# A change to a kernel

A Trainium2 kernel in Tile. Each change is traced through the code before it is run; then its result is given, and at the end why.

## The reference

~~~python
import numpy as np
import jax
import jax.numpy as jnp
def _softmax(x, axis=-1):
    return jax.nn.softmax(x, axis=axis)
def _gelu(x):
    return jax.nn.gelu(x, approximate=True)
def _silu(x):
    return jax.nn.silu(x)
def _sigmoid(x):
    return jax.nn.sigmoid(x)
def _layernorm(x, axis=-1, eps=1e-05):
    m = jnp.mean(x, axis=axis, keepdims=True)
    v = jnp.var(x, axis=axis, keepdims=True)
    return (x - m) / jnp.sqrt(v + eps)
def _scatter_add(tgt, idx, src, axis=0):
    return tgt.at[idx].add(src)
def _segment_sum(src, seg, n):
    return jax.ops.segment_sum(src, seg, n)
kernel_name = 'mk_gnn_preln_d1_gnn_r8_e6f850'
def setup_inputs(seed: int=0):
    np.random.seed(seed)
    _w = jnp.asarray
    def _rec_inputs():
        import jax
        import jax.numpy as jnp
        _gk = jax.random.key(seed)
        x = -0.000202 + 1 * jax.random.normal(jax.random.fold_in(_gk, 1), (12500, 128), jnp.float32)
        _s = jax.random.randint(jax.random.fold_in(_gk, 2), (200000,), 0, 12500, jnp.int32)
        _d = jax.random.randint(jax.random.fold_in(_gk, 3), (200000,), 0, 12500, jnp.int32)
        _loop = jnp.arange(12500, dtype=jnp.int32)
        src = jnp.concatenate([_s, _d, _loop])
        dst = jnp.concatenate([_d, _s, _loop])
        _o = jnp.argsort(dst, stable=True)
        src = src[_o]
        dst = dst[_o]
        edge_attr_20 = -8.62073e-06 + 0.999901 * jax.random.normal(jax.random.fold_in(_gk, 12), (412500, 20), jnp.float32)
        edge_weight = jax.random.uniform(jax.random.fold_in(_gk, 13), (412500,), jnp.float32, 0.0, 0.999999)
        return (x, src, dst, edge_attr_20, edge_weight)
    x, src, dst, edge_attr_20, edge_weight = _rec_inputs()
    def _L0_gnn_setup():
        import jax, jax.numpy as jnp
        import numpy as np
        N_ATOMS = 6250
        N_EDGES = 200000
        N_ATOM_BASIS = 128
        N_RBF = 20
        N_FILTERS = 128
        LOG2 = 0.6931471805599453
        def ssp(x):
            return jax.nn.softplus(x) - LOG2
        key = jax.random.key(seed)
        ks = jax.random.split(key, 16)
        x = jax.random.normal(ks[0], (N_ATOMS, N_ATOM_BASIS), dtype=jnp.float32)
        f_ij = jax.random.normal(ks[1], (N_EDGES, N_RBF), dtype=jnp.float32)
        rcut_ij = jax.random.uniform(ks[2], (N_EDGES,), dtype=jnp.float32)
        idx_i = jnp.sort(jax.random.randint(ks[3], (N_EDGES,), 0, N_ATOMS))
        idx_j = jax.random.randint(ks[4], (N_EDGES,), 0, N_ATOMS)
        s = lambda fi: 1.0 / np.sqrt(fi)
        W_in2f = jax.random.normal(ks[5], (N_ATOM_BASIS, N_FILTERS), dtype=jnp.float32) * s(N_ATOM_BASIS)
        W_f1 = jax.random.normal(ks[6], (N_RBF, N_FILTERS), dtype=jnp.float32) * s(N_RBF)
        b_f1 = jnp.zeros((N_FILTERS,), dtype=jnp.float32)
        W_f2 = jax.random.normal(ks[7], (N_FILTERS, N_FILTERS), dtype=jnp.float32) * s(N_FILTERS)
        b_f2 = jnp.zeros((N_FILTERS,), dtype=jnp.float32)
        W_o1 = jax.random.normal(ks[8], (N_FILTERS, N_ATOM_BASIS), dtype=jnp.float32) * s(N_FILTERS)
        b_o1 = jnp.zeros((N_ATOM_BASIS,), dtype=jnp.float32)
        W_o2 = jax.random.normal(ks[9], (N_ATOM_BASIS, N_ATOM_BASIS), dtype=jnp.float32) * s(N_ATOM_BASIS)
        b_o2 = jnp.zeros((N_ATOM_BASIS,), dtype=jnp.float32)
        return {'x': x, 'f_ij': f_ij, 'rcut_ij': rcut_ij, 'idx_i': idx_i, 'idx_j': idx_j, 'W_in2f': W_in2f, 'W_f1': W_f1, 'b_f1': b_f1, 'W_f2': W_f2, 'b_f2': b_f2, 'W_o1': W_o1, 'b_o1': b_o1, 'W_o2': W_o2, 'b_o2': b_o2}
    _L0_gnn_all = _L0_gnn_setup()
    _L0_gnn_in = {k: v for k, v in _L0_gnn_all.items() if k in ('W_in2f', 'W_f1', 'b_f1', 'W_f2', 'b_f2', 'W_o1', 'b_o1', 'W_o2', 'b_o2')}
    del _L0_gnn_all
    return {'x': x, 'src': src, 'dst': dst, 'edge_attr_20': edge_attr_20, 'edge_weight': edge_weight, 'L0_gnn_W_in2f': _L0_gnn_in['W_in2f'], 'L0_gnn_W_f1': _L0_gnn_in['W_f1'], 'L0_gnn_b_f1': _L0_gnn_in['b_f1'], 'L0_gnn_W_f2': _L0_gnn_in['W_f2'], 'L0_gnn_b_f2': _L0_gnn_in['b_f2'], 'L0_gnn_W_o1': _L0_gnn_in['W_o1'], 'L0_gnn_b_o1': _L0_gnn_in['b_o1'], 'L0_gnn_W_o2': _L0_gnn_in['W_o2'], 'L0_gnn_b_o2': _L0_gnn_in['b_o2']}
def reference(x, src, dst, edge_attr_20, edge_weight, L0_gnn_W_in2f, L0_gnn_W_f1, L0_gnn_b_f1, L0_gnn_W_f2, L0_gnn_b_f2, L0_gnn_W_o1, L0_gnn_b_o1, L0_gnn_W_o2, L0_gnn_b_o2):
    import jax
    import jax.numpy as jnp
    def _L0_gnn_ref(x, f_ij, rcut_ij, idx_i, idx_j, W_in2f, W_f1, b_f1, W_f2, b_f2, W_o1, b_o1, W_o2, b_o2):
        import jax, jax.numpy as jnp
        import numpy as np
        N_ATOMS = 6250
        N_EDGES = 200000
        N_ATOM_BASIS = 128
        N_RBF = 20
        N_FILTERS = 128
        LOG2 = 0.6931471805599453
        def ssp(x):
            return jax.nn.softplus(x) - LOG2
        h = x @ W_in2f
        Wij = ssp(f_ij @ W_f1 + b_f1) @ W_f2 + b_f2
        Wij = Wij * rcut_ij[:, None]
        x_ij = h[idx_j] * Wij
        agg = jax.ops.segment_sum(x_ij, idx_i, num_segments=h.shape[0])
        out = ssp(agg @ W_o1 + b_o1) @ W_o2 + b_o2
        return out
    h = jnp.maximum(_layernorm(x, axis=-1), 0.0)
    x = x + _L0_gnn_ref(h, edge_attr_20, edge_weight, src, dst, L0_gnn_W_in2f, L0_gnn_W_f1, L0_gnn_b_f1, L0_gnn_W_f2, L0_gnn_b_f2, L0_gnn_W_o1, L0_gnn_b_o1, L0_gnn_W_o2, L0_gnn_b_o2)
    return x
~~~

## The kernel

This version passes the check below. Parts that the changes do not touch are left out, as marked.

~~~python
from contextlib import ExitStack
import concourse.bass as bass
import concourse.tile as tile
from concourse import mybir
from concourse.ap import dram_disjoint_views
from concourse.masks import make_identity
from concourse._compat import with_exitstack
F32 = mybir.dt.float32
BF16 = mybir.dt.bfloat16
I32 = mybir.dt.int32
AF = mybir.ActivationFunctionType
ALU = mybir.AluOpType
PSUM = bass.MemoryType.PSUM
P = 128
TG = 16
# ... lines 16 to 22 stand in the diff
BIG = float(1 << 20)
EPS = 1e-5
XT = 14
def ceil_div(a, b):
    return -(-a // b)
@with_exitstack
def gnn_kernel(
    ctx: ExitStack,
    tc: tile.TileContext,
    x: bass.AP,
    src_t: bass.AP,
    dst_t: bass.AP,
    dst_g: bass.AP,
    rcut_t: bass.AP,
    f_t: bass.AP,
    w_in2f: bass.AP,
    w_f1: bass.AP,
    b_f1: bass.AP,
    w_f2: bass.AP,
    b_f2: bass.AP,
    w_o1: bass.AP,
    b_o1: bass.AP,
    w_o2: bass.AP,
    b_o2: bass.AP,
    out: bass.AP,
    n_edges: int,
):
    nc = tc.nc
    N, D = x.shape
    NG, _, RBF, _ = f_t.shape
    NT = NG * TG
    assert D == P and src_t.shape == (P, NT)
    NTILE = ceil_div(N, P)
    SUMT = ceil_div(N + P, P)
    parts = next(n for n in range(3, SUMT + 1) if SUMT % n == 0)
    const = ctx.enter_context(tc.tile_pool(name="const", bufs=1))
    NBLK = NTILE
    QB = QT * NBLK
    assert sum(SEGS) == NG
    NCH = ceil_div(n_edges, CH)
    class Segment:
        def __init__(self, k):
            self.g0 = sum(SEGS[:k])
            self.c0 = self.g0 * NCHUNK
# ... lines 67 to 75 stand in the diff
            self.low_last = low(mean * (N % P or P) / P)
            self.table = tc.dram_tile([QB * self.cap, RW], F32, name=f"slots{k}")
            self.views = dram_disjoint_views(self.table[:, :], VIEWS)
    ident = const.tile([P, P], F32, name="ident")
    make_identity(nc, ident)
    before = const.tile([P, P], F32, name="before")
    nc.gpsimd.memset(before, 1.0)
    nc.gpsimd.affine_select(out=before, in_=before, compare_op=ALU.is_ge, fill=0.0, base=-1,
                            pattern=[[-1, P]], channel_multiplier=1)
    spare = const.tile([P, 1], F32, name="spare")
    nc.gpsimd.iota(spare, pattern=[[1, 1]], base=N, channel_multiplier=1,
                   allow_small_or_imprecise_dtypes=True)
    half = const.tile([P, 1], F32, name="half")
    nc.vector.memset(half, 0.5)
    eps = const.tile([P, 1], F32, name="eps")
    nc.vector.memset(eps, EPS)
    def load(ap, shape, name):
        t = const.tile(shape, F32, name=name)
        nc.sync.dma_start(t, ap)
        return t
    win = load(w_in2f, [P, P], "win")
    wf2 = load(w_f2, [P, P], "wf2")
    wo1 = load(w_o1, [P, P], "wo1")
    wo2 = load(w_o2, [P, P], "wo2")
    bf1 = load(b_f1[:, None], [P, 1], "bf1")
    bo1 = load(b_o1[:, None], [P, 1], "bo1")
    bf2 = load(b_f2[None, :].to_broadcast([P, P]), [P, P], "bf2")
    bo2 = load(b_o2[None, :].to_broadcast([P, P]), [P, P], "bo2")
    wf1 = const.tile([P, P], F32, name="wf1")
    for j in range(NCHUNK):
        nc.sync.dma_start(wf1[32 * j:32 * j + RBF, :], w_f1)
    def spread(t, n):
        return t[:, None, :].to_broadcast([t.shape[0], n, P])
    prow = const.tile([P, CH], BF16, name="prow")
    nc.gpsimd.iota(prow, pattern=[[0, CH]], base=0, channel_multiplier=1,
                   allow_small_or_imprecise_dtypes=True)
    ones = const.tile([P, 1], F32, name="ones")
    nc.vector.memset(ones, 1.0)
    h3 = tc.dram_tile([(NTILE + 1) * P, 3 * P], BF16, name="h3")
    rel_d = tc.dram_tile([NG, TG * P], BF16, name="rel_d")
    first = const.tile([1, NG], I32, name="first")
    nc.sync.dma_start(first, dst_g[:, 0:1].rearrange("g o -> o g"))
    flag = const.tile([1, 1], I32, name="flag")
    after = const.tile([P, P], BF16, name="after")
    nc.gpsimd.memset(after, 1.0)
    nc.gpsimd.affine_select(out=after, in_=after, compare_op=ALU.is_ge, fill=0.0, base=-1,
                            pattern=[[1, P]], channel_multiplier=-1)
    nc.vector.scalar_tensor_tensor(after, ident, BIG, after, op0=ALU.mult, op1=ALU.add)
    less = const.tile([P, P], BF16, name="less")
    nc.vector.tensor_scalar(less, after, -1.0, None, op0=ALU.mult)
    ones_b = const.tile([P, P], BF16, name="ones_b")
# ... lines 127 to 148 stand in the diff
    bad = const.tile([1, 3 * len(SEGS) + 1], F32, name="bad")
    nc.vector.memset(bad, 0.0)
    sums = tc.dram_tile([SUMT * P, P], F32, name="sums")
    segs = [Segment(k) for k in range(len(SEGS))]
    with tc.tile_pool(name="rel", bufs=2) as relp, tc.tile_pool(
        name="rel_ps", bufs=1, space=PSUM
    ) as rel_ps:
        out_of = relp.tile([P, 4], F32, name="out_of", bufs=1)
        nc.vector.memset(out_of, 0.0)
        for k, g0 in enumerate(range(0, NG, P)):
            n = min(P, NG - g0)
            dg = relp.tile([P, TG * P], I32, name="dg")
# ... lines 161 to 163 left out
            rel = relp.tile([P, TG * P], BF16, name="rel")
            nc.vector.tensor_scalar(rel[:n, :], dg[:n, :], d0[:n, :], None, op0=ALU.subtract)
            nc.scalar.dma_start(rel_d[g0:g0 + n, :], rel[:n, :])
            ends = relp.tile([P, 2], F32, name="ends")
            nc.vector.tensor_reduce(ends[:n, 0:1], rel[:n, :], axis=mybir.AxisListType.X, op=ALU.max)
            nc.vector.tensor_reduce(ends[:n, 1:2], rel[:n, :], axis=mybir.AxisListType.X, op=ALU.min)
            nc.vector.tensor_scalar(out_of[:n, 2 * k:2 * k + 1], ends[:n, 0:1], float(P), None,
# ... lines 171 to 173 left out
        worst = relp.tile([P, 1], F32, name="worst", bufs=1)
# ... lines 175 to 177 left out
        nc.vector.tensor_copy(bad[:, 3 * len(SEGS):], nbad)
    with tc.tile_pool(name="ln", bufs=2) as ln, tc.tile_pool(
        name="ln_ps", bufs=2, space=PSUM
    ) as ln_ps:
        for c0 in range(0, NTILE, XT):
            n = min(XT, NTILE - c0)
            full = min(n, N // P - c0)
            xb = ln.tile([P, XT, P], F32, name="xb")
            if full < n:
                nc.vector.memset(xb[:, full:n, :], 0.0)
                nc.sync.dma_start(xb[:N % P, full, :], x[(c0 + full) * P:N, :])
            if full:
                nc.sync.dma_start(
                    xb[:, :full, :],
                    x[c0 * P:(c0 + full) * P, :].rearrange("(c p) f -> p c f", p=P),
# ... lines 193 to 207 left out
            nc.vector.scalar_tensor_tensor(rs[:, :n], r2[:, :n], 1.5, rs[:, :n],
                                           op0=ALU.add, op1=ALU.mult)
            hb = ln.tile([P, XT, 3, P], BF16, name="hb")
            for q in range(0, n, QT):
                m = min(QT, n - q)
                xps = ln_ps.tile([P, QT, P], F32, name="xps")
                for i in range(q, q + m):
                    nc.vector.tensor_scalar(xb[:, i, :], xb[:, i, :], mv[:, i, 0:1], rs[:, i:i + 1],
                                            op0=ALU.subtract, op1=ALU.mult)
# ... lines 217 to 222 left out
                nc.scalar.activation(hb[:, q:q + m, 0, :], hps[:, :m, :], AF.Copy)
                left = ln.tile([P, QT, P], F32, name="left")
                nc.vector.tensor_sub(left[:, :m, :], hps[:, :m, :], hb[:, q:q + m, 0, :])
                nc.scalar.activation(hb[:, q:q + m, 1, :], left[:, :m, :], AF.Copy)
                nc.vector.tensor_sub(hb[:, q:q + m, 2, :], left[:, :m, :], hb[:, q:q + m, 1, :])
            nc.sync.dma_start(
                h3[c0 * P:(c0 + n) * P, :].rearrange("(c p) f -> p c f", p=P),
# ... lines 230 to 233 left out
        nc.sync.dma_start(h3[NTILE * P:, :], none)
    tc.keep_in_program_order(nc.scalar.preload_act_table_set("natural_log_exp_and_others"))
    def softplus_parts(a, r, z, bias):
        nc.scalar.activation(a, z, AF.Abs, bias=bias)
        nc.scalar.activation(r, z, AF.Relu, bias=bias)
    def softplus_end(a, r):
        nc.scalar.activation(a, a, AF.Exp, scale=-1.0)
        nc.scalar.activation(a, a, AF.Ln, bias=half, scale=0.5)
        nc.vector.tensor_add(r, r, a)
    def finish(t0, n, sT, edge, quad, psum):
        n0 = t0 * P
        full = min(n, N // P - t0)
        rest = N - n0 - full * P if full < n else 0
        xo = quad.tile([P, QT, P], F32, name="xo")
        pieces = []
        if full:
            pieces.append((P, slice(0, full), slice(n0, n0 + full * P)))
        if rest:
# ... lines 252 to 261 stand in the diff
        softplus_end(a_n, r_n)
        v = psum.tile([P, QT, P], F32, name="v_out", tag="v")
        for i in range(n):
            nc.tensor.matmul(v[:, i, :], r[:, i, :], wo2, start=True, stop=True)
        for p, cs, rows in pieces:
            xi = xo[:p, cs, :]
            nc.vector.tensor_add(xi, xi, spread(bo2[:p, :], xi.shape[1]))
            nc.vector.tensor_add(xi, xi, v[:p, cs, :])
            nc.sync.dma_start(out[rows, :].rearrange("(c p) f -> p c f", p=p), xi)
    def anyway(edge, quad, psum):
        none = edge.tile([P, SUMT // parts * P], F32, name="none", bufs=1)
# ... lines 273 to 276 left out
        with tc.For_i(0, NG, 1) as g:
            f = edge.tile([P, CH], F32, name="f")
            for j in range(NCHUNK):
                nc.sync.dma_start(f[32 * j:32 * j + RBF, :],
                                  f_t[bass.ds(g, 1), j].rearrange("b k n -> k (b n)"))
            ends = []
            for name, t in (("src", src_t), ("dst", dst_t)):
                e = edge.tile([P, TG], I32, name=name)
                nc.sync.dma_start(e, t[:, bass.ds(g * TG, TG)])
                ends.append(e)
            rcut = edge.tile([P, TG], F32, name="rcut")
            nc.sync.dma_start(rcut, rcut_t[:, bass.ds(g * TG, TG)])
            src = edge.tile([P, TG], F32, name="src_f")
            nc.vector.tensor_copy(src, ends[0])
# ... lines 291 to 297 stand in the diff
            softplus_end(a, r)
            count = edge.tile([P, TG], F32, name="count")
            other = edge.tile([P, TG], F32, name="other")
            row = edge.tile([P, TG], I32, name="row")
            for t in range(TG):
                c, i = divmod(t, QT)
                nodes = psum.tile([P, P], F32, name="nodes")
                nc.tensor.transpose(nodes, src[:, t:t + 1].to_broadcast([P, P]), ident)
                same = quad.tile([P, P], F32, name="same")
                nc.vector.tensor_scalar(same, nodes, src[:, t:t + 1], rcut[:, t:t + 1],
                                        op0=ALU.is_equal, op1=ALU.mult)
                mark = quad.tile([P, P], F32, name="mark")
                nc.vector.scalar_tensor_tensor(mark, nodes, src[:, t:t + 1], before,
                                               op0=ALU.is_equal, op1=ALU.mult,
                                               accum_out=count[:, t:t + 1])
                one = slice(t, t + 1)
                nc.vector.tensor_scalar(other[:, one], src[:, one], -1.0, spare,
                                        op0=ALU.mult, op1=ALU.add)
                nc.vector.scalar_tensor_tensor(other[:, one], count[:, one], 0.0, other[:, one],
                                               op0=ALU.is_gt, op1=ALU.mult)
                nc.vector.tensor_add(row[:, one], other[:, one], src[:, one])
                near = quad.tile([P, 3, P], BF16, name="near")
                nc.gpsimd.indirect_dma_start(
                    out=near.rearrange("p k f -> p (k f)"), out_offset=None, in_=h3[:, :],
                    in_offset=bass.IndirectOffsetOnAxis(ap=ends[1][:, one], axis=0))
                v = psum.tile([P, P], F32, name="v")
                nc.tensor.matmul(v, r[:, c, i * P:(i + 1) * P], wf2, start=True, stop=True)
                hg = quad.tile([P, P], F32, name="hg")
                nc.vector.tensor_add(hg, near[:, 1, :], near[:, 2, :])
                nc.vector.tensor_add(hg, hg, near[:, 0, :])
                m = quad.tile([P, P], F32, name="m")
                nc.vector.tensor_add(m, v, bf2)
                nc.vector.tensor_mul(m, m, hg)
                acc = psum.tile([P, P], F32, name="acc")
                nc.tensor.matmul(acc, same, m, start=True, stop=True)
                o = quad.tile([P, P], F32, name="o")
                nc.scalar.activation(o, acc, AF.Copy)
                nc.gpsimd.indirect_dma_start(
                    out=sums[:, :], out_offset=bass.IndirectOffsetOnAxis(ap=row[:, one], axis=0),
                    in_=o, in_offset=None, compute_op=ALU.add)
        for t0 in range(0, NTILE, QT):
            n = min(QT, NTILE - t0)
            o = quad.tile([P, QT, P], F32, name="s_out")
            nc.sync.dma_start(o[:, :n, :], sums[t0 * P:(t0 + n) * P, :].rearrange("(c p) f -> p c f", p=P))
            tps = psum.tile([P, QT, P], F32, name="t_out", tag="nodes")
            for i in range(n):
                nc.tensor.transpose(tps[:, i, :], o[:, i, :], ident)
            sT = quad.tile([P, QT, P], F32, name="sT")
            nc.scalar.activation(sT[:, :n, :], tps[:, :n, :], AF.Copy)
# ... lines 347 to 353 stand in the diff
        SB = 8
        kept = {}
# ... lines 356 to 361 stand in the diff
            def put(b, e, low, high):
                for r in range(low, high, ZR):
                    n = min(ZR, high - r) * RW
                    todo.append((v[b:e, :, r * RW:r * RW + n],
                                 zero[:e - b, None, :n].to_broadcast([e - b, QT, n])))
            put(0, NBLK, seg.low, seg.cap)
            put(NBLK - 1, NBLK, seg.low_last, seg.low)
            return todo
        class Group:
            def __init__(self, g):
                self.g = g
                self.seg = next(s for s in segs if s.g0 * NCHUNK <= g * NCHUNK < s.c1)
                self.n = min(NCHUNK, NCH - g * NCHUNK)
                if g % NB == 0:
                    f = edge.tile([P, NB, CH], F32, name="f")
                    for j in range(NCHUNK):
                        nc.sync.dma_start(f[32 * j:32 * j + RBF, :, :],
# ... lines 379 to 393 stand in the diff
                    src_i = edge.tile([P, SB * TG], I32, name="src_i")
# ... lines 395 to 433 stand in the diff
                    for t in range(QT):
                        nc.vector.tensor_scalar(at, pcol[:NBLK, :], float(QT * seg.cap),
                                                float(t * seg.cap), op0=ALU.mult, op1=ALU.add)
                        nc.vector.tensor_scalar(begin[:, t * NBLK:(t + 1) * NBLK],
                                                ident[:NBLK, :NBLK], at, None, op0=ALU.mult)
                    nc.tensor.matmul(free, ones_f[:NBLK, :], begin, start=True, stop=False,
                                     skip_group_check=True)
                    kept["begin"] = state.tile([1, QB], F32, name="begin_row")
# ... lines 442 to 458 stand in the diff
                    nc.tensor.matmul(free, m, kept["inb"], start=False, stop=False,
                                     skip_group_check=True)
            def count(self):
                used = state.tile([1, QT, NBLK], F32, name="used")
                nc.vector.tensor_sub(used.rearrange("p t b -> p (t b)"), free[0:1, :],
                                     kept["begin"])
                ext = state.tile([1, 3], F32, name="ext")
                k = 3 * segs.index(self.seg)
                X = mybir.AxisListType.XY
                nc.vector.tensor_reduce(ext[:, 0:1], used, axis=X, op=ALU.max)
                nc.vector.tensor_reduce(ext[:, 1:2], used[:, :, :NBLK - 1], axis=X, op=ALU.min)
                nc.vector.tensor_reduce(ext[:, 2:3], used[:, :, NBLK - 1:], axis=X, op=ALU.min)
                for i, (op, limit) in enumerate(((ALU.is_gt, self.seg.cap),
                                                 (ALU.is_lt, self.seg.low),
# ... lines 473 to 499 stand in the diff
                    j = c * QT + i
                    nc.gpsimd.indirect_dma_start(
                        out=views[j % VIEWS],
                        out_offset=bass.IndirectOffsetOnAxis(ap=self.slot[:, j:j + 1], axis=0),
# ... lines 504 to 572 stand in the diff
    missed = nc.values_load(flag[0:1, 0:1], min_val=0, max_val=P)
# ... lines 574 to 580 stand in the diff
    import numpy as np
    import concourse.bacc as bacc
    from concourse.bass_utils import run_bass_kernel_spmd
    x = np.ascontiguousarray(inputs["x"])
    edge_attr = np.asarray(inputs["edge_attr_20"])
    n_edges, n_rbf = edge_attr.shape
    size = TG * P
    pad = -n_edges % size
# ... lines 589 to 591 left out
    def by_partition(a):
        return np.ascontiguousarray(a.reshape(-1, P).T)
    dst = np.pad(np.asarray(inputs["dst"]), (0, pad), mode="edge")
    f_t = np.pad(edge_attr, ((0, pad), (0, 0)))
    f_t = f_t.reshape(-1, NCHUNK, CH, n_rbf).transpose(0, 1, 3, 2)
# ... lines 597 to 607 left out
    args = [
        nc.dram_tensor(f"in_{k}", a.shape, mybir.dt.from_np(a.dtype), kind="ExternalInput").ap()
        for k, a in arrays.items()
    ]
    args.append(nc.dram_tensor("out_0", x.shape, F32, kind="ExternalOutput").ap())
# ... lines 613 to 616 left out
~~~

## The check

Each version is built for the chip and then run in the instruction-level simulator with its race detector on. The run must end, and the outputs must be finite and agree with the reference within bounds. A version can fail by a data race, a semaphore race, a deadlock, NaN or inf, wrong values, a read of memory that it has not written, or a refusal by the build. The simulator fills memory that was never written with NaN and refuses most reads of bytes that still belong to an earlier tile. Tile gives a tile its slot at its first write; tiles of one tag take their slots in the order in which the code first writes them, while other ready work may be reordered; a deadlock over slots is found when the kernel is built.

## Change 1, to the kernel above

~~~diff
--- before.py
+++ after.py
@@ -16,7 +16,7 @@
 CH = 512
 NCHUNK = TG * P // CH
 QT = CH // P
-SEGS = (66, 66, 54, 16)
+SEGS = (66, 62, 40, 22, 12)
 RW = P + 1
 VIEWS = 16
 ZR = 16
@@ -67,9 +67,8 @@
             self.c1 = min((self.g0 + SEGS[k]) * NCHUNK, NCH)
             mean = SEGS[k] * TG * P / QT * P / N
             spare = QT * TG / 2 * (1 - SEGS[k] / NG)
-            self.cap = ceil_div(mean + spare + 4 * mean ** 0.5, P // QT) * (P // QT)
-            self.cap = int(self.cap)
-            self.T = self.cap * QT // P
+            self.T = 2 * int(ceil_div(mean + spare + 4 * mean ** 0.5, 2 * P // QT))
+            self.cap = self.T * P // QT
             def low(m):
                 return max(0, int(m - spare / 2 - 5 * m ** 0.5)) // ZR * ZR
             self.low = low(mean)
@@ -127,22 +126,25 @@
     nc.vector.memset(ones_b, 1.0)
     ones_f = const.tile([P, P], F32, name="ones_f")
     nc.vector.memset(ones_f, 1.0)
-    blocks = const.tile([P, NBLK], BF16, name="blocks")
-    nc.gpsimd.iota(blocks, pattern=[[1, NBLK]], base=0, channel_multiplier=0,
-                   allow_small_or_imprecise_dtypes=True)
     places = const.tile([P, P], F32, name="places")
     nc.gpsimd.iota(places, pattern=[[1, P]], base=0, channel_multiplier=0,
                    allow_small_or_imprecise_dtypes=True)
     pcol = const.tile([P, 1], F32, name="pcol")
     nc.gpsimd.iota(pcol, pattern=[[0, 1]], base=0, channel_multiplier=1,
                    allow_small_or_imprecise_dtypes=True)
+    nbf1 = const.tile([P, 1], F32, name="nbf1")
+    nc.vector.tensor_scalar(nbf1, bf1, -1.0, None, op0=ALU.mult)
     bf2_p = const.tile([3, P], BF16, name="bf2_p")
     left = const.tile([1, P], F32, name="bf2_left")
+    with tc.tile_pool(name="bias_ps", bufs=1, space=PSUM) as bias_ps:
+        b12 = bias_ps.tile([1, P], F32, name="b12")
+        nc.tensor.matmul(b12, bf1, wf2, start=True, stop=True)
+        nc.vector.tensor_add(left, b12, bf2[0:1, :])
     for k in range(3):
         part = const.tile([1, P], BF16, name=f"bf2_{k}")
-        nc.vector.tensor_copy(part, left if k else bf2[0:1, :])
+        nc.vector.tensor_copy(part, left)
         if k < 2:
-            nc.vector.tensor_sub(left, left if k else bf2[0:1, :], part)
+            nc.vector.tensor_sub(left, left, part)
         nc.sync.dma_start(bf2_p[k:k + 1, :], part)
     zero = const.tile([P, ZR * RW], F32, name="zero")
     nc.gpsimd.memset(zero, 0.0)
@@ -252,10 +254,10 @@
             pieces.append((rest, slice(full, n), slice(n0 + full * P, N)))
         for p, cs, rows in pieces:
             nc.scalar.dma_start(xo[:p, cs, :], x[rows, :].rearrange("(c p) f -> p c f", p=p))
-        z = psum.tile([P, 2, CH], F32, name="z_out", tag="z", bufs=1)[:, 0, :n * P]
+        z = psum.tile([P, 2, CH], F32, name="z_out", tag="z")[:, 0, :n * P]
         nc.tensor.matmul(z, wo1, sT, start=True, stop=True)
-        a = edge.tile([P, QT, P], F32, name="a_out", tag="a")
-        r = edge.tile([P, QT, P], F32, name="r_out", tag="r")
+        a = edge.tile([P, QT, P], F32, name="a_out")
+        r = edge.tile([P, QT, P], F32, name="r_out")
         a_n = a[:, :n, :].rearrange("p c f -> p (c f)")
         r_n = r[:, :n, :].rearrange("p c f -> p (c f)")
         softplus_parts(a_n, r_n, z, bo1)
@@ -291,7 +293,7 @@
             a = edge.tile([P, NCHUNK, CH], F32, name="a")
             r = edge.tile([P, NCHUNK, CH], F32, name="r")
             for c in range(NCHUNK):
-                z = psum.tile([P, 2, CH], F32, name="z", bufs=1)[:, 0, :]
+                z = psum.tile([P, 2, CH], F32, name="z")[:, 0, :]
                 nc.tensor.matmul(z, wf1[32 * c:32 * c + RBF, :], f[32 * c:32 * c + RBF, :],
                                  start=True, stop=True)
                 softplus_parts(a[:, c, :], r[:, c, :], z, bf1)
@@ -347,7 +349,7 @@
             finish(t0, n, sT[:, :n, :].rearrange("p c f -> p (c f)"), edge, quad, psum)
     with tc.tile_pool(name="edge", bufs=2) as edge, tc.tile_pool(
         name="quad", bufs=3
-    ) as quad, tc.tile_pool(name="psum", bufs=2, space=PSUM) as psum, tc.tile_pool(
+    ) as quad, tc.tile_pool(name="psum", bufs=1, space=PSUM) as psum, tc.tile_pool(
         name="state", bufs=1
     ) as state, tc.tile_pool(name="state_ps", bufs=1, space=PSUM) as state_ps:
         NB = 2
@@ -356,6 +358,8 @@
         agg = state.tile([P, NBLK, P], F32, name="agg")
         free = state_ps.tile([P, CH], F32, name="free")[:, :QB]
         free_v = free.rearrange("p (t b) -> p t b", b=NBLK)
+        count_ps = state_ps.tile([P, P], F32, name="count_ps")
+        nc.scalar.activation(count_ps, places, AF.Copy)
         def clear(seg):
             v = seg.table[:, :].rearrange("(b t c) f -> b t (c f)", t=QT, c=seg.cap)
             todo = []
@@ -379,15 +383,11 @@
                                           f_t[g:g + NB, j].rearrange("b k n -> k b n"))
                     kept["f"] = f
                 self.f = kept["f"][:, g % NB, :]
-                self.rel = edge.tile([P, TG * P], BF16, name="rel")
+                self.rel = edge.tile([P, TG * P], BF16, name="rel", bufs=4)
                 nc.sync.dma_start(self.rel, rel_d[g:g + 1, :].to_broadcast([P, TG * P]))
-                self.near = edge.tile([P, 3, P], BF16, name="near")
-                with ExitStack() as order:
-                    if "near" in kept:
-                        order.enter_context(tc.issue_after(kept["near"]))
-                    start = nc.sync.value_load(first[0:1, g:g + 1], min_val=0, max_val=N - 1)
-                kept["near"] = nc.sync.dma_start(self.near.rearrange("p k f -> p (k f)"),
-                                                 h3[bass.ds(start, P), :]).ins
+                self.near = edge.tile([P, 3, P], BF16, name="near", bufs=4)
+                start = nc.sync.value_load(first[0:1, g:g + 1], min_val=0, max_val=N - 1)
+                nc.sync.dma_start(self.near.rearrange("p k f -> p (k f)"), h3[bass.ds(start, P), :])
                 if g % SB == 0:
                     w = min(SB, NG - g) * TG
                     cols = slice(g * TG, g * TG + w)
@@ -395,39 +395,55 @@
                     nc.sync.dma_start(src_i[:, :w], src_t[:, cols])
                     rcut = edge.tile([P, SB * TG], F32, name="rcut")
                     nc.sync.dma_start(rcut[:, :w], rcut_t[:, cols])
+                    kept["cols"] = [w, src_i, rcut]
+                self.cols = kept["cols"]
+                self.at = slice(g % SB * TG, (g % SB + 1) * TG)
+                self.inb = {}
+                self.pair = {}
+            def columns(self):
+                if len(self.cols) == 3:
+                    w, src_i, _ = self.cols
                     part = edge.tile([P, SB * TG], I32, name="part")
                     nc.vector.tensor_scalar(part[:, :w], src_i[:, :w], 7, None,
                                             op0=ALU.logical_shift_right)
-                    blk = edge.tile([P, SB * TG], BF16, name="blk")
+                    blk = edge.tile([P, SB * TG], F32, name="blk")
                     nc.vector.tensor_copy(blk[:, :w], part[:, :w])
                     nc.vector.tensor_scalar(src_i[:, :w], src_i[:, :w], P - 1, None,
                                             op0=ALU.bitwise_and)
                     place = edge.tile([P, SB * TG], F32, name="place")
                     nc.vector.tensor_copy(place[:, :w], src_i[:, :w])
-                    kept["cols"] = rcut, blk, place
-                cols = slice(g % SB * TG, (g % SB + 1) * TG)
-                self.rcut, self.blk, self.place = (t[:, cols] for t in kept["cols"])
-                self.a = edge.tile([P, NCHUNK, CH], F32, name="a")
-                self.r = edge.tile([P, NCHUNK, CH], F32, name="r")
-                self.inb = edge.tile([P, TG, NBLK], BF16, name="inb")
-                self.top = edge.tile([P, TG], F32, name="top")
-                self.slot = edge.tile([P, TG], I32, name="slot")
+                    self.cols += [blk, place]
+                self.rcut, self.blk, self.place = (t[:, self.at] for t in self.cols[2:])
             def hidden(self, c):
-                z = psum.tile([P, 2, CH], F32, name="z", bufs=1)
+                z = psum.tile([P, 2, CH], F32, name="z")
                 for k in range(2):
                     rows = slice(32 * (c + k), 32 * (c + k) + RBF)
                     nc.tensor.matmul(z[:, k, :], wf1[rows, :], self.f[rows, :],
                                      start=True, stop=True)
-                softplus_parts(self.a[:, c:c + 2, :], self.r[:, c:c + 2, :], z, bf1)
-            def hidden_end(self):
-                softplus_end(self.a[:, :self.n, :], self.r[:, :self.n, :])
+                a = quad.tile([P, 2, CH], F32, name="a", bufs=2)
+                nc.scalar.activation(a, z, AF.Abs, bias=bf1)
+                nc.scalar.activation(a, a, AF.Exp, scale=-1.0)
+                self.pair[c] = z, a
+            def hidden_log(self, c):
+                _, a = self.pair[c]
+                nc.scalar.activation(a, a, AF.Ln, bias=half, scale=0.5)
+            def hidden_end(self, c):
+                z, a = self.pair[c]
+                r = quad.tile([P, 2, CH], F32, name="r")
+                nc.vector.scalar_tensor_tensor(r, z, nbf1, a, op0=ALU.max, op1=ALU.add)
+                self.pair[c] = r
+            def blocks(self, c):
+                inb = quad.tile([P, QT, NBLK], BF16, name="inb")
+                nc.vector.tensor_tensor(
+                    inb, count_ps[:, None, :NBLK].to_broadcast([P, QT, NBLK]),
+                    self.blk[:, c * QT:(c + 1) * QT, None].to_broadcast([P, QT, NBLK]),
+                    op=ALU.is_equal)
+                self.inb[c] = inb.rearrange("p t b -> p (t b)")
             def rank(self, c):
                 seg = self.seg
                 if c == 0:
-                    nc.vector.tensor_tensor(
-                        self.inb, blocks[:, None, :].to_broadcast([P, TG, NBLK]),
-                        self.blk[:, :, None].to_broadcast([P, TG, NBLK]), op=ALU.is_equal)
-                inb = self.inb[:, c * QT:(c + 1) * QT, :].rearrange("p t b -> p (t b)")
+                    self.top = edge.tile([P, TG], F32, name="top")
+                    self.slot = edge.tile([P, TG], I32, name="slot", bufs=4)
                 if self.g * NCHUNK + c == seg.c0:
                     begin = state.tile([NBLK, QB], F32, name="begin")
                     at = state.tile([NBLK, 1], F32, name="begin_at")
@@ -442,17 +458,19 @@
                     nc.scalar.activation(kept["begin"], free[0:1, :], AF.Copy)
                 else:
                     self.pass_on()
-                nc.tensor.matmul(free, after, inb, start=False, stop=False, skip_group_check=True)
+                nc.tensor.matmul(free, after, self.inb[c], start=False, stop=False,
+                                 skip_group_check=True)
+                kept["inb"] = self.inb[c]
+            def rank_end(self, c):
                 nc.vector.tensor_reduce(self.top[:, c * QT:(c + 1) * QT], free_v,
                                         axis=mybir.AxisListType.X, op=ALU.max)
-                kept["inb"] = inb
-                if self.g * NCHUNK + c == seg.c1 - 1:
+                if self.g * NCHUNK + c == self.seg.c1 - 1:
                     self.pass_on()
                     self.count()
                 if c == self.n - 1:
                     w = self.n * QT
                     nc.vector.tensor_scalar(self.slot[:, :w], self.top[:, :w], BIG,
-                                            float(QB * seg.cap - 1),
+                                            float(QB * self.seg.cap - 1),
                                             op0=ALU.subtract, op1=ALU.min)
             def pass_on(self):
                 for m in (less, ones_b):
@@ -473,27 +491,37 @@
                                                  (ALU.is_lt, self.seg.low_last))):
                     nc.vector.tensor_scalar(bad[:, k + i:k + i + 1], ext[:, i:i + 1],
                                             float(limit), None, op0=op)
-            def message(self, c):
+            def window(self, c):
                 at = quad.tile([P, CH], BF16, name="at")
                 nc.vector.tensor_tensor(at, self.rel[:, c * CH:(c + 1) * CH], prow, op=ALU.is_equal)
-                picked = psum.tile([P, QT, P], F32, name="picked")
+                self.pick = at
+            def picked(self, c, at):
+                ps = psum.tile([P, QT, P], F32, name="picked")
                 for i in range(QT):
                     for k in range(3):
-                        nc.tensor.matmul(picked[:, i, :], at[:, i * P:(i + 1) * P],
+                        nc.tensor.matmul(ps[:, i, :], at[:, i * P:(i + 1) * P],
                                          self.near[:, k, :], start=k == 0, stop=k == 2)
-                hg = quad.tile([P, QT, P], F32, name="hg")
+                hg = quad.tile([P, QT, P], F32, name="hg", bufs=2)
                 for i in range(QT):
                     j = c * QT + i
-                    nc.scalar.activation(hg[:, i, :], picked[:, i, :], AF.Copy,
+                    nc.scalar.activation(hg[:, i, :], ps[:, i, :], AF.Copy,
                                          scale=self.rcut[:, j:j + 1])
+                return hg
+            def value(self, c):
                 v = psum.tile([P, QT, P], F32, name="v")
                 nc.tensor.matmul(v.rearrange("p t f -> p (t f)"), ones_b[:3, :], spread(bf2_p, QT),
                                  start=True, stop=False, skip_group_check=True)
+                r = self.pair[c // 2 * 2][:, c % 2, :]
                 for i in range(QT):
-                    nc.tensor.matmul(v[:, i, :], self.r[:, c, i * P:(i + 1) * P], wf2,
+                    nc.tensor.matmul(v[:, i, :], r[:, i * P:(i + 1) * P], wf2,
                                      start=False, stop=True, skip_group_check=True)
-                o = quad.tile([P, QT, RW], F32, name="o", bufs=5)
-                nc.vector.tensor_copy(o[:, :, P], self.place[:, c * QT:(c + 1) * QT])
+                return v
+            def message(self, c, v, hg):
+                if c % 2 == 0:
+                    kept["o"] = quad.tile([P, 2 * QT, RW], F32, name="o", bufs=4)
+                    w = min(2, self.n - c) * QT
+                    nc.vector.tensor_copy(kept["o"][:, :w, P], self.place[:, c * QT:c * QT + w])
+                o = kept["o"][:, c % 2 * QT:(c % 2 + 1) * QT, :]
                 nc.vector.tensor_mul(o[:, :, :P], v, hg)
                 views = self.seg.views
                 for i in range(QT):
@@ -504,69 +532,141 @@
                         in_=o[:, i, :],
                         in_offset=None,
                     )
-        def collect(seg, b):
-            i = b % QT
-            if i == 0:
-                kept["acc"] = psum.tile([P, QT, P], F32, name="acc", bufs=1)
-            acc = kept["acc"]
-            T = seg.T
-            most = max(s.T for s in segs)
-            m = edge.tile([P, most, RW], F32, name="slots", bufs=3)
-            nc.sync.dma_start(m[:, :T, :].rearrange("p t f -> p (t f)"),
-                              seg.table[b * T * P:(b + 1) * T * P, :]
-                              .rearrange("(p t) f -> p (t f)", t=T))
-            to = edge.tile([P, most, P], F32, name="to")
-            nc.vector.tensor_tensor(to[:, :T, :], places[:, None, :].to_broadcast([P, T, P]),
-                                    m[:, :T, P:].to_broadcast([P, T, P]), op=ALU.is_equal)
-            for t in range(T):
-                nc.tensor.matmul(acc[:, i, :], m[:, t, :P], to[:, t, :],
-                                 start=t == 0, stop=t == T - 1)
-            if i == QT - 1 or b == NBLK - 1:
-                b0 = b - i
-                sums_b = agg[:, b0:b + 1, :]
-                if seg is segs[0]:
-                    nc.scalar.activation(sums_b, acc[:, :i + 1, :], AF.Copy)
-                else:
-                    nc.vector.tensor_add(sums_b, sums_b, acc[:, :i + 1, :])
-                if seg is segs[-1]:
-                    finish(b0, i + 1, sums_b.rearrange("p c f -> p (c f)"), edge, quad, psum)
+        class Collect:
+            def __init__(self, seg):
+                self.seg = seg
+                self.H = seg.T // 2
+                self.m, self.to, self.acc, self.done = {}, {}, {}, None
+            def load(self, u):
+                b, h = divmod(u, 2)
+                T, H = self.seg.T, self.H
+                m = edge.tile([P, 7, RW], F32, name="m", bufs=4)
+                nc.sync.dma_start(m[:, :H, :], self.seg.table[b * T * P:(b + 1) * T * P, :]
+                                  .rearrange("(p t) f -> p t f", t=T)[:, h * H:(h + 1) * H, :])
+                self.m[u] = m
+            def compare(self, u):
+                H = self.H
+                to = edge.tile([P, 7, P], F32, name="to", bufs=3)
+                nc.vector.tensor_tensor(to[:, :H, :], count_ps[:, None, :].to_broadcast([P, H, P]),
+                                        self.m[u][:, :H, P:].to_broadcast([P, H, P]),
+                                        op=ALU.is_equal)
+                self.to[u] = to
+            def add(self, u):
+                b, h = divmod(u, 2)
+                i = b % QT
+                if i == 0 and h == 0:
+                    self.acc[b // QT] = psum.tile([P, QT, P], F32, name="acc", bufs=2)
+                acc = self.acc[b // QT]
+                m, to = self.m.pop(u), self.to.pop(u)
+                for t in range(self.H):
+                    nc.tensor.matmul(acc[:, i, :], m[:, t, :P], to[:, t, :],
+                                     start=h == 0 and t == 0, stop=h == 1 and t == self.H - 1)
+                if h == 1 and (i == QT - 1 or b == NBLK - 1):
+                    self.done = b
+            def keep(self):
+                if self.done is not None:
+                    b, self.done = self.done, None
+                    b0 = b // QT * QT
+                    acc = self.acc.pop(b // QT)
+                    sums_b = agg[:, b0:b + 1, :]
+                    if self.seg is segs[0]:
+                        nc.scalar.activation(sums_b, acc[:, :b + 1 - b0, :], AF.Copy)
+                    else:
+                        nc.vector.tensor_add(sums_b, sums_b, acc[:, :b + 1 - b0, :])
+                    return b0, b + 1 - b0, sums_b.rearrange("p c f -> p (c f)")
         groups = {}
-        def front(k):
-            if k >= NCH:
-                return
-            g, c = divmod(k, NCHUNK)
-            if c == 0:
-                groups[g] = Group(g)
-            now = groups[g]
-            now.rank(c)
-            if c % 2 == 0:
-                now.hidden(c)
-            if c == now.n - 1:
-                now.hidden_end()
-        for to, zeros in clear(segs[0]):
-            nc.scalar.dma_start(to, zeros)
-        for k in range(NCHUNK):
-            front(k)
+        LG, LR, LZ = 12, 6, 4
+        def of(k):
+            return groups[k // NCHUNK], k % NCHUNK
+        hgs, ats = {}, {}
+        def step(k, units=()):
+            def has(j):
+                return 0 <= j < NCH
+            j = k + LG
+            if has(j) and j % NCHUNK == 0:
+                groups[j // NCHUNK] = Group(j // NCHUNK)
+            for c, u in units:
+                if u + 2 < 2 * NBLK:
+                    c.load(u + 2)
+            j = k + LR + 1
+            if has(j):
+                g, c = of(j)
+                if c == 0:
+                    g.columns()
+                g.blocks(c)
+            j = k + LZ - 2
+            if has(j) and j % 2 == 0:
+                g, c = of(j)
+                g.hidden_end(c)
+            if has(k + 2):
+                g, c = of(k + 2)
+                g.window(c)
+                ats[k + 2] = g.pick
+            if has(k):
+                g, c = of(k)
+                v = g.value(c)
+                g.message(c, v, hgs.pop(k))
+            if has(k + 1):
+                g, c = of(k + 1)
+                hgs[k + 1] = g.picked(c, ats.pop(k + 1))
+            for c in collects[:-1]:
+                c.keep()
+            for c, u in units:
+                c.compare(u)
+            j = k + LR
+            if has(j):
+                g, c = of(j)
+                g.rank(c)
+            j = k + LZ
+            if has(j) and j % 2 == 0:
+                g, c = of(j)
+                g.hidden(c)
+            j = k + LZ - 1
+            if has(j) and j % 2 == 0:
+                g, c = of(j)
+                g.hidden_log(c)
+            for c, u in units:
+                c.add(u)
+            j = k + LR
+            if has(j):
+                g, c = of(j)
+                g.rank_end(c)
+        zeros = {}
+        units = {}
+        collects = [Collect(seg) for seg in segs]
+        U = 2 * NBLK
         for s, seg in enumerate(segs):
-            side = []
+            span = seg.c1 - seg.c0
             if s + 1 < len(segs):
-                side += [lambda d=d: nc.sync.dma_start(d[0], d[1]) for d in clear(segs[s + 1])]
-            first_clear = len(side)
-            span = seg.c1 - seg.c0
-            at = {}
-            for i, f in enumerate(side):
-                at.setdefault(seg.c0 + i * (span - 8) // first_clear, []).append(f)
+                todo = clear(segs[s + 1])
+                for i, d in enumerate(todo):
+                    zeros.setdefault(seg.c0 + i * (span - 10) // len(todo), []).append(d)
             if s:
-                for b in range(NBLK):
-                    at.setdefault(seg.c0 + 8 + b * (span - 12) // NBLK, []).append(
-                        lambda b=b: collect(segs[s - 1], b))
-            for k in range(seg.c0, seg.c1):
-                groups[k // NCHUNK].message(k % NCHUNK)
-                front(k + NCHUNK)
-                for f in at.get(k, ()):
-                    f()
-        for b in range(NBLK):
-            collect(segs[-1], b)
+                for u in range(U):
+                    units.setdefault(seg.c0 + 10 + u * (span - 11) // U, []).append(
+                        (collects[s - 1], u))
+        for to, z in clear(segs[0]):
+            nc.scalar.dma_start(to, z)
+        with tc.manual_schedule():
+            for k in range(-LG, NCH):
+                for d in zeros.get(k, ()):
+                    nc.sync.dma_start(*d)
+                now = units.get(k, ())
+                for c, u in now:
+                    if u == 0:
+                        c.load(0)
+                        c.load(1)
+                step(k, now)
+                if k + 1 == NCH:
+                    collects[-2].keep()
+        last = collects[-1]
+        for u in range(U):
+            last.load(u)
+            last.compare(u)
+            last.add(u)
+            done = last.keep()
+            if done:
+                finish(*done, edge, quad, psum)
         worst = state.tile([1, 1], F32, name="worst")
         nc.vector.tensor_reduce(worst, bad, axis=mybir.AxisListType.X, op=ALU.max)
         nc.vector.tensor_copy(flag, worst)
@@ -574,7 +674,7 @@
     with tc.If(missed > 0):
         with tc.tile_pool(name="any_e", bufs=2) as edge, tc.tile_pool(
             name="any_q", bufs=2
-        ) as quad, tc.tile_pool(name="any_ps", bufs=2, space=PSUM) as psum:
+        ) as quad, tc.tile_pool(name="any_ps", bufs=1, space=PSUM) as psum:
             anyway(edge, quad, psum)
 _WEIGHTS = ["W_in2f", "W_f1", "b_f1", "W_f2", "b_f2", "W_o1", "b_o1", "W_o2", "b_o2"]
 def kernel(**inputs):
~~~

### Trace

1. Hunks in order.
- `SEGS` becomes five segments. `T` becomes even, and `cap = T*P//QT`.
- `blocks` is removed. `nbf1 = -bf1` is added, and `bf1 @ wf2` (PSUM `b12`) is folded into `bf2_p`.
- `finish`: `z_out` loses `bufs=1`; `a_out` and `r_out` get tags of their own.
- `anyway`: `z` takes the pool default. The `psum` and `any_ps` pools drop to `bufs=1`.
- New PSUM tile `count_ps`, copied from `places`.
- `rel` and `near` get 4 slots; the `issue_after` chain on `value_load` is removed.
- `Group` is split into stages. Tags: `a` (2 slots), `r` (3), `inb` (3), `slot` (4), `hg` (2), `o` (4, doubled in size).
- `Collect` works in half blocks: `m` `[P, 7, RW]` (4 slots), `to` (3), `acc` (2).
- `step` runs under `tc.manual_schedule()`, followed by a tail for the last segment.

2. Constants. NCHUNK=4, QT=4, NBLK=98, QB=392, U=196. With 412500 edges, NG=202 and NCH=806. The sum 66+62+40+22+12=202 satisfies the assert. The last group has n=806-804=2.

3. Does H fit the 7 of `m` and `to`? The mean is SEGS·5.243, and `T = 2*ceil(sum/64)`.
- 66: 346.0+21.5+74.4=442.0, ceiling 7, T=14, H=7, cap=448.
- 62: 325.1+22.2+72.1=419.4, ceiling 7, H=7.
- 40: 209.7+25.7+57.9=293.3, H=5, cap=320.
- 22: 115.3+28.5+43.0=186.8, H=3.
- 12: 62.9+30.1+31.7=124.7, H=2.

All are at most 7. Every cap is a multiple of ZR=16, and QT·cap = T·P matches the slice `b * T * P:(b + 1) * T * P`.

4. PSUM banks. `z` takes 2, `picked` 1, `v` 1 (shared with `v_out`), `acc` 2, `free` 1 and `count_ps` 1, which is 8 of 8. `bias_ps` closes earlier. `anyway` uses z 2, nodes 1, v 1 and acc 1, which is 5.

5. SBUF per partition, in bytes.
- edge: f 8192, rel 16384, near 3072, five column tags 5120, top and slot about 400, m 4×3616=14464, to 10752, a_out and r_out 8192. Total about 66600.
- quad: a 8192, r 12288, inb 2400, at 3072, hg 4096, o 4×4128=16512, xo 6144. Total about 52700.
- state: agg 50176 plus about 4700.
- - const: about 18400.

The sum is near 188 KiB against roughly 208 KiB.

6. Arithmetic and operands. `max(z, -b1) + a` equals relu(z+b1) − b1 + a. The term `b12 = bf1ᵀ·wf2`, added to `bf2` in `left`, restores the missing b1·W2. Only `value` uses `bf2_p`; `anyway` keeps `bf2` with the full softplus. `tensor_add(left, b12, ...)`, `hidden_end`, `blocks` and `compare` each take one PSUM tensor input, which is the limit that the Trainium skill page "PSUM — Partial Sum Buffer" states. `count_ps` is written in fp32 by ScalarE before any read, and afterwards only VectorE reads it. `blk` is now F32, and values 0..97 compare exactly.

7. First writes, in steps. For even chunk j, `hidden` runs at j-4, `hidden_log` at j-3, `hidden_end` at j-2, and `value` at j and j+1. For any chunk j, `window` runs at j-2, `picked` at j-1, `blocks` at j-7, and `rank` and `rank_end` at j-6. `slot` of group g is written at step 4g-3 and first read at 4g. `columns` runs at 4g-7, after the group is built at 4g-12. For chunk 804, `w = min(2, 2)*4 = 8` covers both halves of `o`. Each read has an earlier writer in program order.

8. Does the single `z` slot deadlock? Within step k (even), `hidden_end(k+2)` is written before `hidden(k+4)`. The last reader of the old `z` therefore precedes the new write, and Tile orders the pair.

9. Other slot counts.
- `r`: at step j-2 the live tiles are j-2 and j, and j-4 ended at step j-3; 3 slots suffice.
- `hg`: `message(k)` precedes `picked(k+1)`.
- `at`: two are live.
- `inb(j)`: last read by `pass_on` in `rank(j+1)` at step j-5. `blocks(j+2)` comes earlier in that step, so three are live out of 3.
- `rel(g)`, `near(g)`: written at step 4g-12 and last read at 4g+1 and 4g+2. Group g+4 writes at 4g+4, so 4 slots hold.
- `f`: the tile of groups g and g+1 is last read at 4g+2; the tile two later is written at 4g+4.

No cycle appears here.

10. Do two units in one step overrun `m`? The units of segment 3 run over span 46, with u·35/196 giving about 6 per step. At the first such step `load(0)` and `load(1)` run, then `step` issues `load(2)` to `load(7)` for u=0..5, since 5·35//196=0. All eight loads are written before any `compare` or `add`. `m` has 4 slots, so `load(4)` waits on the sync queue until `add(0)` has read tile 0.

11. Follow that wait. The loads come before the compute of the step. This is step 770 (760+10). A `Group` is built only when (k+12)%4==0, and it precedes the loads. The sync queue blocking is harmless if compute frees the slots. On VectorE, `compare(0..5)` are all written before `add(0..5)` on TensorE, and `to` has 3 slots. `compare(3)` waits for `add(0)`.

12. What does `add(0)` stand behind on TensorE? In the step's order it follows `rank(k+6)` and `hidden(k+4)`. The page "TensorE: Matmul & The Clock Gate" states that matmuls start and end in program order.
- `rank` needs `inb` (written before the compares) and the previous `rank_end`, from step k-1.
- `hidden` needs `hidden_end`, which is also before the compares, and `f`, loaded earlier.

So `add(0)` can run, which frees `to` and `m`, and `compare(3)` proceeds. The `to` and `m` chains resolve even in strict order.

13. `acc` and `keep`. A block of four ends at u%8==7. With at most 6 units per step, `done` is set at most once per step and `keep` runs in the next step, before the compares. Two slots hold, because the third `acc` begins 8 units later. For segment 3 the last unit falls at 770+195·35//196=804, so `keep` at step 805 takes it. Earlier segments end at c1-2 or before, and the next segment's units start 12 steps later, so the writes to `agg` stay in segment order. In `add`, `start` is set only at h=0, t=0, and columns i of one bank are filled one group after another.

14. Table order. The last scatter of segment s-1 is at step c0-1, and the first `load` is at c0+10. The clears of segment s+1 end before c1-10, and its scatters start at c1. How `views` and `table` accesses are tied together is not printed; program order places clear, scatter and load correctly.

15. The removed `issue_after` chained each `value_load` behind the previous `near` load, which bounded live registers. Program order in the loop still alternates them. What `tc.manual_schedule()` does with that order, or with a slot wait as in step 10, is left open here.

16. Weighing. No printed line gives a certain fault. The riskiest new accesses are the eight `m` loads and six `to` writes over 4 and 3 slots at step 770. They are closed by `c.add(u)` depending on `c.compare(u)` and on no later compare. A slot deadlock at build is the first remaining possibility, and a DRAM race on the tables is the second. The forecast is a pass.

Verdict before the run: it passes the check (chance of passing: 62 in 100).

### Result

The version gave wrong values.

~~~text
output 0 (12500, 128): relative error 3.901e-02 (under 2e-2 is asked for); farthest at (11785, 114): 1.5356682538986206 for 3.0228095054626465
~~~

## Trying a fix

The message reports a relative error of 3.901e-02, farthest at row 11785. That row is in block 92 (92*128 = 11776). Segment 3's units run at `760 + 10 + u*35//196`. Blocks 92 to 95 end at u=191. The short last set, blocks 96 and 97, ends at u=195. Since 191*35//196 and 195*35//196 are both 34, both ends fall in step 804. The change's `self.done = b` stores 95, then overwrites it with 97 before step 805 calls `keep`. So segment 3's sums for blocks 92 to 95 never reach `agg`. Step 13 overlooked this short set. A repair must hold both ends and drain both. A list does so without moving any unit; segments with wider spans never collide.

~~~diff
--- before.py
+++ after.py
@@ -537,5 +537,5 @@
                 self.seg = seg
                 self.H = seg.T // 2
-                self.m, self.to, self.acc, self.done = {}, {}, {}, None
+                self.m, self.to, self.acc, self.done = {}, {}, {}, []
             def load(self, u):
                 b, h = divmod(u, 2)
@@ -563,8 +563,8 @@
                                      start=h == 0 and t == 0, stop=h == 1 and t == self.H - 1)
                 if h == 1 and (i == QT - 1 or b == NBLK - 1):
-                    self.done = b
+                    self.done.append(b)
             def keep(self):
-                if self.done is not None:
-                    b, self.done = self.done, None
+                if self.done:
+                    b = self.done.pop(0)
                     b0 = b // QT * QT
                     acc = self.acc.pop(b // QT)
@@ -611,5 +611,6 @@
                 hgs[k + 1] = g.picked(c, ats.pop(k + 1))
             for c in collects[:-1]:
-                c.keep()
+                while c.keep():
+                    pass
             for c, u in units:
                 c.compare(u)
~~~

Step 805 now adds blocks 92 to 95 and then 96 and 97 to `agg`, before the last segment's tail. The two `acc` tiles alive at once fit its 2 slots: blocks 88 to 91 end at offset 32 and are kept at step 803, before u=192 opens the third set in step 804. The tail keeps after every unit, so it returns one set. No space is added. A second numerical fault hidden behind this one is the remaining risk, and looks small. Chance of passing: 93 in 100.

The patched version passed the check.

The pass confirms that draining every recorded end mends the values; the patched version was not run on a chip. The patch cures the fault: the list holds both ends, and `while c.keep()` issues both pending adds. The try says that a repair must hold both ends, which is too strict: by the code, a `c.keep()` after each `c.add(u)` would also issue both adds (not run). It gives up nothing of the change. `collects[-2].keep()` after the last step drains at most one entry; it finds none, because step 805 has drained the list and no unit lands in that step.

## Why change 1 failed

The rule comes from the code: a one-entry variable written twice between reads drops the first value. Before the change, `collect` added to `agg` under the same condition at once, so nothing was pending. The add is missing from the program itself, so a chip would return wrong values too (not run).

The trace in hindsight. Step 13 visited the right place and closed it wrongly: "A block of four ends at u%8==7. With at most 6 units per step, `done` is set at most once per step". It took endings to be always 8 units apart and skipped the second half of the condition, `or b == NBLK - 1`, although step 2 had computed NBLK=98, which leaves two blocks over.

The same step worked out the step of the last unit. The same sum for the ending before it would have shown the overwrite. Step 16 inherited the error with "No printed line gives a certain fault".

The slot deadlock and the table race that step 16 named as possibilities were not reported, and the patched version passed. Steps 10 to 12, which resolve the waits on `m` and `to`, hold.

To carry over. When a change defers work through a single pending variable that is drained once per step, list every index that sets it, the short last group included, and map each to its step under the densest schedule. Two setters in one step drop the first piece of work.
